# A change to a kernel

A Trainium2 kernel in raw Bass. Each change is traced through the code before it is run; then its result is given, and at the end why.

## The inputs

From the reference program:

~~~python
kernel_name = 'mk_gnn_preln_d1_gnn_r64_70a215'
_drawn_inputs = setup_inputs
def setup_inputs(seed: int=0):
    np.random.seed(seed)
    _w = jnp.asarray
    def _rec_inputs():
        import jax
        import jax.numpy as jnp
        _gk = jax.random.key(seed)
        x = -0.000202 + 1 * jax.random.normal(jax.random.fold_in(_gk, 1), (100000, 64), jnp.float32)
        _s = jax.random.randint(jax.random.fold_in(_gk, 2), (25000,), 0, 100000, jnp.int32)
        _d = jax.random.randint(jax.random.fold_in(_gk, 3), (25000,), 0, 100000, jnp.int32)
        _loop = jnp.arange(100000, dtype=jnp.int32)
        src = jnp.concatenate([_s, _d, _loop])
        dst = jnp.concatenate([_d, _s, _loop])
        _o = jnp.argsort(dst, stable=True)
        src = src[_o]
        dst = dst[_o]
        return (x, src, dst)
    x, src, dst = _rec_inputs()
    def _L0_gnn_setup():
        import jax, jax.numpy as jnp
        import numpy as np
        N = 100000
        D = 64
        H = 128
        E = 25000
        key = jax.random.key(seed)
        k_nodes, k_edges, k_w1, k_w2 = jax.random.split(key, 4)
        nodes = jax.random.normal(k_nodes, (N, D), dtype=jnp.float32)
        edges = jax.random.randint(k_edges, (E, 2), 0, N, dtype=jnp.int32)
        W1 = jax.random.normal(k_w1, (2 * D, H), dtype=jnp.float32) * (1.0 / np.sqrt(2 * D))
        b1 = jnp.zeros((H,), dtype=jnp.float32)
        W2 = jax.random.normal(k_w2, (H, D), dtype=jnp.float32) * (1.0 / np.sqrt(H))
        b2 = jnp.zeros((D,), dtype=jnp.float32)
        return {'nodes': nodes, 'edges': edges, 'W1': W1, 'b1': b1, 'W2': W2, 'b2': b2}
    _L0_gnn_all = _L0_gnn_setup()
    _L0_gnn_in = {k: v for k, v in _L0_gnn_all.items() if k in ('W1', 'b1', 'W2', 'b2')}
    del _L0_gnn_all
    return {'x': x, 'src': src, 'dst': dst, 'L0_gnn_W1': _L0_gnn_in['W1'], 'L0_gnn_b1': _L0_gnn_in['b1'], 'L0_gnn_W2': _L0_gnn_in['W2'], 'L0_gnn_b2': _L0_gnn_in['b2']}
def setup_inputs(seed=0):
    import zlib
    import numpy as np
    out = dict(_drawn_inputs(seed))
    spreads = {'L0_gnn_b1': (0.0, 0.1), 'L0_gnn_b2': (0.0, 0.1)}
    factors = {}
    for name, (base, spread) in spreads.items():
        noise = np.random.default_rng([zlib.crc32(name.encode()), seed]).standard_normal(out[name].shape)
        drawn = base * np.exp(spread * noise) if base else spread * noise
        out[name] = jnp.asarray(drawn.astype(out[name].dtype))
    for name, factor in factors.items():
        out[name] = (out[name] * factor).astype(out[name].dtype)
    return out
~~~

## The kernel

This version passes the check below. Parts that the changes do not touch are left out, as marked.

~~~python
from contextlib import ExitStack
import concourse.bass as bass
from concourse import mybir
F32 = mybir.dt.float32
BF16 = mybir.dt.bfloat16
I32 = mybir.dt.int32
ALU = mybir.AluOpType
ACT = mybir.ActivationFunctionType
AX = mybir.AxisListType
P = 128
BANK = 512
ENDS = 2
TILES = 2
SLOTS = TILES * ENDS
PER_ROUND = 2
PARTS = 3
EPS = 1e-5
FAR = 1 << 23
def gnn_layer(
    nc: bass.Bass,
    x: bass.AP,
    src: bass.AP,
# ... lines 23 to 28 left out
):
    N, D = x.shape
    E = src.shape[0]
    H = W1.shape[1]
    assert H == P and 2 * D == P
    ROUND = PER_ROUND * TILES
    COLS = -(-E // P)
    COLS += -COLS % ROUND
    LAST = E - (P - 1) * COLS
    assert 1 < LAST <= COLS
    BITS = COLS.bit_length()
    assert N << BITS < 1 << 31
    BLOCKS = -(-(COLS + 4 * TILES) * ENDS // P)
    WIDE = BLOCKS * P // ENDS
    R = 8
    CHUNK = P * R
    NCH = -(-N // CHUNK)
    NCH += NCH % 2
    OVER = NCH * CHUNK - N
    assert 0 <= OVER <= CHUNK
    LEAST = NCH + 2
    MOST = COLS // ROUND
    assert LEAST < MOST
    FILL = 25
    NF = N // (P * FILL)
    REST = N - NF * P * FILL
    REST_P = 32
    REST_R = REST // REST_P
    assert REST_P * REST_R == REST and REST_R <= FILL
    FC = 2
    FB = 3
    STEPS = (NCH - FC) // FC
    assert STEPS % FB == 0 and NCH % FC == 0
    acc = [nc.dram_tensor(f"accumulator_{n}", [N + P, D], F32).ap() for n in ("src", "dst")]
    dense = nc.dram_tensor("dense", [NCH * CHUNK, D], F32).ap()
    tile_rows = nc.dram_tensor("tile_rows", [WIDE * ENDS, P], F32).ap()
    with ExitStack() as ctx:
        def sb(name, shape, dt=F32):
            return ctx.enter_context(nc.sbuf_tensor(name, shape, dt))
        def sem(name):
            return ctx.enter_context(nc.semaphore(name))
        ident = sb("ident", [P, P])
        ones = sb("ones", [P, P])
        before = sb("before", [P, P], BF16)
        spare = sb("spare", [P, 1])
        column = sb("column", [P, COLS])
        eps = sb("eps", [P, 1])
        root_of = sb("root_of", [P, 1])
# ... lines 77 to 90 left out
        moves = sb("moves", [P, COLS], I32)
        edges = sb("edges", [P, WIDE, ENDS])
        turned_list = sb("turned_list", [P, BLOCKS, P])
        counts = sb("counts", [P, 2])
        kept = sb("kept", [P, 1])
        flags = sb("flags", [P, 4])
        zero_fill = sb("zero_fill", [P, FILL, D])
        b2_fill = sb("b2_fill", [P, FILL, D])
        rounds_f = sb("rounds_f", [1, 2])
        rounds_i = sb("rounds_i", [1, 2], I32)
        g_idx = [sb(f"g_idx{u}", [P, SLOTS], I32) for u in range(2)]
        s_idx = [sb(f"s_idx{u}", [P, SLOTS], I32) for u in range(2)]
        rows = [sb(f"rows{u}", [P, SLOTS, D]) for u in range(2)]
        upd = [sb(f"upd{u}", [P, SLOTS, D]) for u in range(2)]
        ends = [sb(f"ends{u}", [P, SLOTS, P]) for u in range(2)]
        same = [sb(f"same{u}", [P, SLOTS, P], BF16) for u in range(2)]
        same_b = sb("same_b", [P, SLOTS, P], BF16)
        dup = sb("dup", [P, SLOTS])
        away = sb("away", [P, SLOTS])
        e_sum = sb("e_sum", [P, SLOTS])
# ... lines 111 to 120 left out
        e_part = sb("e_part", [P, PARTS, SLOTS, D], BF16)
# ... lines 122 to 131 left out
        n_hid = sb("n_hid", [P, 2, BANK])
        n_out = sb("n_out", [P, R, D])
        fs = [sb(f"fs{b}", [P, FC, R, D]) for b in range(FB)]
        fd = [sb(f"fd{b}", [P, FC, R, D]) for b in range(FB)]
        fn = [sb(f"fn{b}", [P, FC, R, D]) for b in range(FB)]
        bank = [ctx.enter_context(nc.psum_tensor(f"bank{b}", [P, BANK], F32)) for b in range(8)]
        E_TURN, E_HID, E_MSG, E_UPD, N_TURN, N_HID, N_MSG = bank[0], bank[1], bank[2], bank[3], bank[4], bank[5:7], bank[7]
# ... lines 139 to 142 left out
        zeroed = sem("zeroed")
# ... lines 144 to 148 left out
        filled = sem("filled")
# ... lines 150 to 153 left out
        added = [sem(f"added_{n}") for n in ("src", "dst")]
        pool_steps = sem("pool_steps")
        scattered = sem("scattered")
        all_scattered = sem("all_scattered")
        ends_in = [sem(f"ends_in{u}") for u in range(2)]
        same_set = sem("same_set")
        before_set = sem("before_set")
        dup_set = sem("dup_set")
        away_set = sem("away_set")
        s_idx_set = sem("s_idx_set")
# ... lines 164 to 178 left out
        e_split_set = sem("e_split_set")
        e_upd_made = sem("e_upd_made")
        e_upd_set = sem("e_upd_set")
# ... lines 182 to 197 left out
        n_out_free = sem("n_out_free")
        f_in = [sem(f"f_in{b}") for b in range(FB)]
        f_stored = [sem(f"f_stored{b}") for b in range(FB)]
        f_summed = sem("f_summed")
        f_out_set = sem("f_out_set")
        COUNTED = 7
        FILL_MADE = COUNTED + 5
        KEPT = FILL_MADE + 4
        LISTED = KEPT + 3 + 4 * BITS + 7
        SETUP_DONE = LISTED + 3 + 1
        N_FILLS = 2 * (NF + 1)
        ALL_WEIGHTS = 16 * 6
        ALL_CONSTS = 6
        GROUPS = [list(range(b, min(b + 4, BLOCKS))) for b in range(0, BLOCKS, 4)]
        assert len(GROUPS) <= 6
        block = ctx.enter_context(nc.Block())
        def flat(a):
            return a.rearrange("p s d -> p (s d)")
        def each(a):
            return a.unsqueeze(2).to_broadcast([a.shape[0], a.shape[1], D])
        def columns(k, first):
            return flat(edges[:, bass.ds(k * ROUND + first, TILES), :])
        def more_rounds(engine):
            engine.wait_ge(rounds_set, 1)
            return engine.value_load(rounds_i[0:1, 0:1], min_val=0, max_val=MOST - LEAST)
        @block.sync
        def _(sp):
            sp.wait_ge(padded, 3)
            for raw, first in ((s_raw, src), (d_raw, dst)):
                for lo, hi in ((0, 112), (112, P - 1)):
                    sp.dma_start(raw[lo:hi, :], first[lo * COLS:hi * COLS].rearrange("(p n) -> p n", n=COLS)
                                 ).then_inc(lists_in, 16)
                sp.dma_start(raw[P - 1:P, 0:LAST], first[(P - 1) * COLS:E][None, :]).then_inc(lists_in, 16)
            for lo, hi in ((0, 112), (112, P - 1)):
                sp.dma_start(d_next[lo:hi, :], dst[lo * COLS + 1:hi * COLS + 1].rearrange("(p n) -> p n", n=COLS)
                             ).then_inc(lists_in, 16)
            sp.dma_start(d_next[P - 1:P, 0:LAST - 1], dst[(P - 1) * COLS + 1:E][None, :]).then_inc(lists_in, 16)
            def fill(i, what):
                for c in range(NF):
                    sp.dma_start(acc[i][c * P * FILL:(c + 1) * P * FILL, :].rearrange("(p r) d -> p r d", p=P),
                                 what[:]).then_inc(filled, 16)
                sp.dma_start(acc[i][NF * P * FILL:N, :].rearrange("(p r) d -> p r d", p=REST_P),
                             what[0:REST_P, 0:REST_R]).then_inc(filled, 16)
            sp.wait_ge(zeroed, 1)
            fill(1, zero_fill)
            sp.wait_ge(setup, FILL_MADE)
            fill(0, b2_fill)
            def load_ends(u, first_row):
                sp.dma_start(flat(ends[u][:]),
                             tile_rows[bass.ds(first_row, SLOTS), :].rearrange("s q -> (s q)").partition_broadcast(P)
                             ).then_inc(ends_in[u], 16)
            def load_x(first):
                sp.dma_start(nx[:], x[bass.ds(first, CHUNK), :].rearrange("(p r) d -> p r d", p=P)).then_inc(n_in, 16)
            def sp_round(k, load, old):
                for u in range(2):
                    sp.wait_ge(same_set, k * 2 + (u + 1))
                    load_ends(u, k * (ROUND * ENDS) + (u + 2) * SLOTS)
                if load:
                    sp.wait_ge(n_xh_set, k + 1)
                    load_x(k * CHUNK + (CHUNK - OVER))
                if old:
                    sp.wait_ge(n_out_set, k)
                    sp.dma_start(dense[bass.ds(k * CHUNK - CHUNK, CHUNK), :].rearrange("(p r) d -> p r d", p=P),
                                 n_out[:]).then_inc(n_stored, 16)
                    sp.wait_ge(n_stored, k * 16)
                    sp.sem_inc(n_out_free, 1)
# ... lines 264 to 274 left out
            with sp.Fori(NCH + 1, more + LEAST) as k:
                sp_round(k, False, False)
            sp.wait_ge(all_scattered, 1)
            def load_step(b, first):
                for to, whence, at in ((fs, acc[0], first), (fd, acc[1], first), (fn, dense, first + OVER)):
                    sp.dma_start(to[b][:], whence[bass.ds(at, FC * CHUNK), :].rearrange("(c p r) d -> p c r d", p=P, c=FC)
                                 ).then_inc(f_in[b], 16)
            for c in range(FC):
                start = c * CHUNK - OVER if c else 0
                for to, whence, at in ((fs, acc[0], start), (fd, acc[1], start), (fn, dense, c * CHUNK)):
                    sp.dma_start(to[0][:, c], whence[at:at + CHUNK, :].rearrange("(p r) d -> p r d", p=P)
                                 ).then_inc(f_in[0], 16)
            for t in range(1, FB):
                load_step(t, FC * t * CHUNK - OVER)
            with sp.Fori(1, STEPS // FB) as k:
                for b in range(FB):
                    sp.wait_ge(f_stored[b], k * 16 + (16 if b == 0 else 0))
                    load_step(b, k * (FC * FB * CHUNK) + (FC * b * CHUNK - OVER))
            sp.wait_ge(f_stored[0], 16 * (STEPS // FB + 1))
            load_step(0, FC * STEPS * CHUNK - OVER)
        @block.gpsimd
        def _(pool):
            nc.gpsimd.memset(zero_fill[:], 0.0).then_inc(zeroed, 1)
            nc.gpsimd.memset(ones[:], 1.0).then_inc(consts, 1)
            nc.gpsimd.memset(eps[:], EPS).then_inc(consts, 1)
            pool.wait_ge(consts, 1)
            nc.gpsimd.affine_select(out=ident[:], in_=ones[:], compare_op=ALU.is_equal, fill=0.0, base=0,
                                    pattern=[[-1, P]], channel_multiplier=1).then_inc(consts, 1)
            nc.gpsimd.affine_select(out=before[:], in_=ones[:], compare_op=ALU.is_gt, fill=0.0, base=0,
                                    pattern=[[-1, P]], channel_multiplier=1).then_inc(consts, 1)
            nc.gpsimd.iota(column[:], [[1, COLS]], base=0, channel_multiplier=0,
                           allow_small_or_imprecise_dtypes=True).then_inc(consts, 1)
            nc.gpsimd.iota(spare[:], [[0, 1]], base=N, channel_multiplier=1,
                           allow_small_or_imprecise_dtypes=True).then_inc(consts, 1)
            pool.wait_ge(zeroed, 1)
            for i in range(ENDS):
                pool.dma_start(acc[i][N:N + P, :], zero_fill[:, 0, :]).then_inc(added[i], 16)
            pool.sem_inc(scattered, 1)
            def gather(u, s):
                pool.indirect_dma_start(
                    out=rows[u][:, s, :], out_offset=None, in_=x[:, :],
                    in_offset=bass.IndirectOffsetOnAxis(ap=g_idx[u][:, s:s + 1], axis=0)).then_inc(gathered[u], 16)
            def scatter(u, s, done):
                pool.wait_ge(added[s % ENDS], done)
                pool.sem_inc(pool_steps, 1)
                pool.indirect_dma_start(
                    out=acc[s % ENDS][:, :],
                    out_offset=bass.IndirectOffsetOnAxis(ap=s_idx[u][:, s:s + 1], axis=0),
                    in_=upd[u][:, s, :], in_offset=None, compute_op=ALU.add).then_inc(added[s % ENDS], 16)
            def scatter_tile(u, t, k):
                if t == 0:
                    pool.wait_ge(e_upd_set, k * 2 + (u + 1))
                    pool.wait_ge(s_idx_set, k * 2 + (u + 1))
                    pool.sem_inc(pool_steps, 1)
                for end in range(ENDS):
                    scatter(u, ENDS * t + end, k * (16 * ROUND) + 16 * (u * TILES + t + 1))
                if t == 0:
                    pool.sem_inc(scattered, 1)
            more = more_rounds(pool)
            for i in range(3):
                pool.wait_ge(g_idx_set, i + 1)
                if i == 2:
                    pool.wait_ge(e_centred, 1)
                for s in range(SLOTS):
                    gather(i % 2, s)
            pool.wait_ge(filled, 16 * N_FILLS)
            with pool.Fori(0, more + (LEAST - 1)) as k:
                for u in range(2):
                    pool.wait_ge(g_idx_set, k * 2 + (u + 4))
                    pool.wait_ge(e_centred, k * 2 + (u + 2))
                    pool.sem_inc(pool_steps, 1)
                    for t in range(TILES):
                        for end in range(ENDS):
                            gather(1 - u, ENDS * t + end)
                        scatter_tile(u, t, k)
            for u in range(2):
                for t in range(TILES):
                    scatter_tile(u, t, more + (LEAST - 1))
            for i in range(ENDS):
                pool.wait_ge(added[i], more * (16 * ROUND) + 16 * (LEAST * ROUND + 1))
            pool.sem_inc(all_scattered, 1)
        @block.scalar
        def _(act):
# ... lines 358 to 374 left out
            def square_pair(m):
                act.wait_ge(e_centred, m)
                nc.scalar.activation(e_sq[:], e_cen[:], ACT.Square).then_inc(e_squared, 1)
            def root_pair(m):
                act.wait_ge(e_var_set, m)
                nc.scalar.activation(e_std[:], e_var[:], ACT.Sqrt, bias=eps[:], scale=1.0 / D).then_inc(e_std_set, 1)
            def turn_pair(m):
                act.wait_ge(e_turned, m)
                nc.scalar.copy(e_hT[:], E_TURN[:, 0:TILES * P]).then_inc(e_hT_set, 1)
            def part_pair(which, whole, ready, n):
                act.wait_ge(ready, n)
                nc.scalar.copy(e_part[:, which], whole[:]).then_inc(e_part_set, 1)
            def act_slot(u, k, new):
                n, m = k * 2 + (u + 1), k * 2 + (u + 2)
                square_pair(m)
                root_pair(m)
                act.wait_ge(e_hid_made, n)
                nc.scalar.activation(e_hid[:].rearrange("p e t n -> p (e t n)"), E_HID[:], ACT.Relu,
                                     bias=b1c[:]).then_inc(e_hid_set, 1)
                if new and u == 1:
                    act.wait_ge(n_turned, k + 1)
                    nc.scalar.copy(n_hT[:], N_TURN[:]).then_inc(n_hT_set, 1)
                turn_pair(m)
                if new and u == 0:
                    act.wait_ge(n_centred, k + 1)
                    nc.scalar.activation(n_sq[:], n_cen[:], ACT.Square).then_inc(n_squared, 1)
                part_pair(0, e_msg, e_msg_set, n)
                if new and u == 0:
                    act.wait_ge(n_var_set, k + 1)
                    nc.scalar.activation(n_std[:], n_var[:], ACT.Sqrt, bias=eps[:], scale=1.0 / D
                                         ).then_inc(n_std_set, 1)
                for half in range(2):
                    if new and u == 1:
                        act.wait_ge(n_hid_made, k * 2 + (half + 1))
                        nc.scalar.activation(n_hid[:, half], N_HID[half][:], ACT.Relu, bias=b1c[:]
                                             ).then_inc(n_hid_set, 1)
                    if half == 0:
                        part_pair(1, e_rest, e_rest_set, n)
                act.wait_ge(scattered, n)
                act.wait_ge(e_upd_made, n)
                nc.scalar.copy(flat(upd[u][:]), E_UPD[:, 0:SLOTS * D]).then_inc(e_upd_set, 1)
            more = more_rounds(act)
            square_pair(1)
            root_pair(1)
            turn_pair(1)
            for u in range(2):
                act_slot(u, 0, True)
            with act.Fori(1, NCH) as k:
                for u in range(2):
                    act_slot(u, k, True)
            with act.Fori(NCH, more + LEAST) as k:
                for u in range(2):
                    act_slot(u, k, False)
            def store_step(b, first, count):
                act.wait_ge(f_out_set, count)
                act.dma_start(out[bass.ds(first, FC * CHUNK), :].rearrange("(c p r) d -> p c r d", p=P, c=FC),
                              fs[b][:]).then_inc(f_stored[b], 16)
            act.wait_ge(f_out_set, 1)
            act.dma_start(out[0:CHUNK, :].rearrange("(p r) d -> p r d", p=P), fs[0][:, 0]).then_inc(f_stored[0], 16)
            act.wait_ge(f_stored[0], 16)
            act.dma_start(out[CHUNK - OVER:2 * CHUNK - OVER, :].rearrange("(p r) d -> p r d", p=P), fs[0][:, 1]
# ... lines 436 to 445 left out
        def _(dve):
            count = [0]
            def step(ins):
                count[0] += 1
                ins.then_inc(setup, 1)
                dve.wait_ge(setup, count[0])
# ... lines 452 to 492 left out
            step(nc.vector.tensor_scalar(shift_i[:], packed[:, BITS % 2], BITS, None, ALU.arith_shift_right))
            step(nc.vector.tensor_copy(edges[:, 0:COLS, 0], shift_i[:]))
            step(nc.vector.tensor_copy(edges[:, 0:COLS, 1], d_raw[:]))
            step(nc.vector.tensor_copy(flat(edges[:, COLS:, :]), spare[:].to_broadcast([P, (WIDE - COLS) * ENDS])))
            step(nc.vector.tensor_scalar(moves[:], column[:], kept[:, 0:1], None, ALU.is_ge))
            for e in range(ENDS):
                step(nc.vector.copy_predicated(edges[:, 0:COLS, e], moves[:], spare[:].to_broadcast([P, COLS])))
            assert count[0] == LISTED
            dve.wait_ge(sums, 2)
            step(nc.vector.tensor_reduce(rounds_f[:, 0:1], bank[6][0:1, 0:P], AX.X, ALU.max))
# ... lines 503 to 509 left out
            def prepare(u, cols):
                nc.vector.tensor_scalar(g_idx[u][:], cols, float(N - 1), None, ALU.min).then_inc(g_idx_set, 1)
            def centre_pair(u, m):
                nc.vector.tensor_reduce(e_sum[:], rows[u][:], AX.X, ALU.add).then_inc(e_summed, 1)
                dve.wait_ge(e_summed, m)
                nc.vector.scalar_tensor_tensor(out=e_cen[:], in0=each(e_sum[:]), scalar=-1.0 / D, in1=rows[u][:],
                                               op0=ALU.mult, op1=ALU.add).then_inc(e_centred, 1)
            def var_pair(m):
                dve.wait_ge(e_squared, m)
                nc.vector.tensor_reduce(e_var[:], e_sq[:], AX.X, ALU.add).then_inc(e_var_set, 1)
            def node_pair(m):
                dve.wait_ge(e_std_set, m)
                nc.vector.reciprocal(e_inv[:], e_std[:]).then_inc(e_inv_set, 1)
                dve.wait_ge(e_inv_set, m)
                nc.vector.scalar_tensor_tensor(out=e_h[:], in0=e_cen[:], scalar=0.0, in1=each(e_inv[:]),
                                               op0=ALU.max, op1=ALU.mult).then_inc(e_h_set, 1)
            def dve_slot(u, k, new, old):
                n, m = k * 2 + (u + 1), k * 2 + (u + 2)
                dve.wait_ge(gathered[1 - u], k * (16 * SLOTS) + 16 * SLOTS * (u + 1))
                centre_pair(1 - u, m)
                dve.wait_ge(ends_in[u], k * 16 + 16)
                nc.vector.tensor_tensor(same[u][:], ends[u][:],
                                        columns(k, u * TILES).unsqueeze(2).to_broadcast([P, SLOTS, P]),
                                        ALU.is_equal).then_inc(same_set, 1)
                var_pair(m)
                dve.wait_ge(same_set, n)
                nc.vector.tensor_tensor(same_b[:], same[u][:], before[:].unsqueeze(1).to_broadcast([P, SLOTS, P]),
                                        ALU.mult).then_inc(before_set, 1)
                dve.wait_ge(e_turned, n)
                node_pair(m)
                dve.wait_ge(before_set, n)
                nc.vector.tensor_reduce(dup[:], same_b[:], AX.X, ALU.add).then_inc(dup_set, 1)
                if new and u == 0:
                    dve.wait_ge(n_in, k * 16 + 16)
                    nc.vector.tensor_reduce(n_sum[:], nx[:], AX.X, ALU.add).then_inc(n_summed, 1)
                dve.wait_ge(dup_set, n)
                nc.vector.scalar_tensor_tensor(out=away[:], in0=dup[:], scalar=0.0,
                                               in1=spare[:].to_broadcast([P, SLOTS]),
                                               op0=ALU.is_gt, op1=ALU.mult).then_inc(away_set, 1)
                if new and u == 0:
                    dve.wait_ge(n_summed, k + 1)
                    nc.vector.scalar_tensor_tensor(out=n_cen[:], in0=each(n_sum[:]), scalar=-1.0 / D, in1=nx[:],
                                                   op0=ALU.mult, op1=ALU.add).then_inc(n_centred, 1)
                if old and u == 1:
                    dve.wait_ge(n_msg_made, k)
                    dve.wait_ge(n_out_free, k)
                    nc.vector.scalar_tensor_tensor(out=n_out[:], in0=N_MSG[:].rearrange("p (r d) -> p r d", r=R),
                                                   scalar=flags[:, 2:3], in1=n_xh[:], op0=ALU.mult,
                                                   op1=ALU.add).then_inc(n_out_set, 1)
                dve.wait_ge(away_set, n)
                dve.wait_ge(scattered, n)
                nc.vector.tensor_tensor(s_idx[u][:], columns(k, u * TILES), away[:], ALU.max).then_inc(s_idx_set, 1)
                prepare(1 - u, columns(k, (u + 3) * TILES))
                dve.wait_ge(e_msg_made, n)
                nc.vector.tensor_tensor(e_msg[:], E_MSG[:, 0:SLOTS * D].rearrange("p (s d) -> p s d", s=SLOTS),
                                        b2r[:].unsqueeze(1).to_broadcast([P, SLOTS, D]), ALU.add
                                        ).then_inc(e_msg_set, 1)
                if new and u == 0:
                    dve.wait_ge(n_squared, k + 1)
                    nc.vector.tensor_reduce(n_var[:], n_sq[:], AX.X, ALU.add).then_inc(n_var_set, 1)
                dve.wait_ge(e_msg_set, n)
                dve.wait_ge(e_part_set, k * 4 + (2 * u + 1))
                nc.vector.tensor_tensor(e_rest[:], e_msg[:], e_part[:, 0], ALU.subtract).then_inc(e_rest_set, 1)
                if new and u == 0:
                    dve.wait_ge(n_std_set, k + 1)
                    nc.vector.reciprocal(n_inv[:], n_std[:]).then_inc(n_inv_set, 1)
                    dve.wait_ge(n_inv_set, k + 1)
                    nc.vector.scalar_tensor_tensor(out=n_h[:], in0=n_cen[:], scalar=0.0, in1=each(n_inv[:]),
                                                   op0=ALU.max, op1=ALU.mult).then_inc(n_h_set, 1)
                if new and u == 1:
                    dve.wait_ge(n_h_set, k + 1)
                    nc.vector.tensor_tensor(n_xh[:], nx[:], n_h[:], ALU.add).then_inc(n_xh_set, 1)
                dve.wait_ge(e_rest_set, n)
                dve.wait_ge(e_part_set, k * 4 + (2 * u + 2))
                nc.vector.tensor_tensor(e_part[:, 2], e_rest[:], e_part[:, 1], ALU.subtract).then_inc(e_split_set, 1)
            more = more_rounds(dve)
            for i in range(3):
                if i == 2:
                    dve.wait_ge(gathered[0], 16 * SLOTS)
# ... lines 589 to 599 left out
            with dve.Fori(NCH + 1, more + LEAST) as k:
                for u in range(2):
                    dve_slot(u, k, False, False)
            def sum_step(b, landed, count):
                dve.wait_ge(f_in[b], landed)
                nc.vector.tensor_tensor(fs[b][:], fs[b][:], fd[b][:], ALU.add).then_inc(f_summed, 1)
                dve.wait_ge(f_summed, count)
                nc.vector.tensor_tensor(fs[b][:], fs[b][:], fn[b][:], ALU.add).then_inc(f_out_set, 1)
            for t in range(FB):
                sum_step(t, 96 if t == 0 else 48, t + 1)
            with dve.Fori(1, STEPS // FB) as k:
                for b in range(FB):
                    sum_step(b, k * 48 + (96 if b == 0 else 48), k * FB + (b + 1))
            sum_step(0, 48 * (STEPS // FB) + 96, STEPS + 1)
        @block.tensor
        def _(pe):
            pe.wait_ge(consts, ALL_CONSTS)
            pe.wait_ge(setup, COUNTED)
            nc.tensor.matmul(bank[7][:, 0:2], ones[:], counts[:], start=True, stop=True).then_inc(sums, 1)
            pe.wait_ge(setup, KEPT)
            nc.tensor.transpose(bank[6][0:1, 0:P], kept[:], ident[:]).then_inc(sums, 1)
            pe.wait_ge(setup, LISTED)
            for n, group in enumerate(GROUPS):
                for b in group:
# ... lines 624 to 629 left out
            def turn_pair(m):
                pe.wait_ge(e_h_set, m)
                for t in range(TILES):
                    last = nc.tensor.transpose(E_TURN[:, t * P:(t + 1) * P],
                                               flat(e_h[:, ENDS * t:ENDS * (t + 1), :]), ident[:])
                last.then_inc(e_turned, 1)
            def turn_chunk(k):
                pe.wait_ge(n_h_set, k + 1)
                for r in range(R // 2):
                    last = nc.tensor.transpose(N_TURN[:, r * P:(r + 1) * P], flat(n_h[:, 2 * r:2 * r + 2, :]), ident[:])
                last.then_inc(n_turned, 1)
            def hidden_chunk(k):
                pe.wait_ge(n_hT_set, k + 1)
                for half in range(2):
                    part = slice(half * D, half * D + D)
                    nc.tensor.matmul(N_HID[half][:], w1s[part, :], n_hT[part, :], start=True, stop=True
                                     ).then_inc(n_hid_made, 1)
            def message_chunk(k, half):
                pe.wait_ge(n_hid_set, k * 2 + (half - 1))
                for r in range(R // 2):
                    o = (2 * r + half) * D
                    last = nc.tensor.matmul(N_MSG[:, o:o + D], n_hid[:, half, r * P:(r + 1) * P], w2[:],
                                            start=True, stop=True)
                if half == 1:
                    last.then_inc(n_msg_made, 1)
            def pe_slot(u, k, new, old):
                n, m = k * 2 + (u + 1), k * 2 + (u + 2)
                pe.wait_ge(e_hT_set, n)
                for end, w in enumerate((w1, w1x)):
                    last = nc.tensor.matmul(E_HID[:, end * TILES * P:(end + 1) * TILES * P], w[:], e_hT[:],
                                            start=True, stop=True)
                last.then_inc(e_hid_made, 1)
                if old and u == 0:
                    message_chunk(k, 0)
                if new and u == 1:
                    turn_chunk(k)
                turn_pair(m)
                pe.wait_ge(e_hid_set, n)
                for t in range(TILES):
                    for end in range(ENDS):
                        s = ENDS * t + end
                        last = nc.tensor.matmul(E_MSG[:, s * D:(s + 1) * D], e_hid[:, end, t, :], w2[:],
                                                start=True, stop=True)
                last.then_inc(e_msg_made, 1)
                if old and u == 0:
                    message_chunk(k, 1)
                if new and u == 1:
                    hidden_chunk(k)
                pe.wait_ge(e_split_set, n)
                pe.wait_ge(same_set, n)
                for s in range(SLOTS):
                    for part in range(PARTS):
                        last = nc.tensor.matmul(E_UPD[:, s * D:(s + 1) * D], same[u][:, s, :], e_part[:, part, s, :],
                                                start=(part == 0), stop=(part == PARTS - 1))
                last.then_inc(e_upd_made, 1)
            more = more_rounds(pe)
            turn_pair(1)
            for u in range(2):
                pe_slot(u, 0, True, False)
            with pe.Fori(1, NCH) as k:
                for u in range(2):
                    pe_slot(u, k, True, True)
            for u in range(2):
                pe_slot(u, NCH, False, True)
            with pe.Fori(NCH + 1, more + LEAST) as k:
                for u in range(2):
                    pe_slot(u, k, False, False)
_INS = ["x", "src", "dst", "L0_gnn_W1", "L0_gnn_b1", "L0_gnn_W2", "L0_gnn_b2"]
def kernel(**inputs):
    import numpy as _np
    import concourse.bacc as _bacc
    from concourse import mybir as _mybir
    from concourse.bass_utils import run_bass_kernel_spmd as _run
    nc = _bacc.Bacc("TRN2", target_bir_lowering=False, num_devices=1)
    arrays, args = {}, []
    for name in _INS:
        a = _np.ascontiguousarray(inputs[name])
        arrays[f"in_{name}_dram"] = a
        args.append(nc.dram_tensor(f"in_{name}_dram", a.shape, _mybir.dt.from_np(a.dtype), kind="ExternalInput").ap())
    out = nc.dram_tensor("out_dram", arrays["in_x_dram"].shape, _mybir.dt.float32, kind="ExternalOutput").ap()
    gnn_layer(nc, *args, out)
    r = _run(nc, [arrays], core_ids=[0])
    return r.results[0]["out_dram"]
~~~

## The check

Each version is built for the chip and then run in the instruction-level simulator with its race detector on. The run must end, and the outputs must be finite and agree with the reference within bounds. A version can fail by a data race, a semaphore race, a deadlock, NaN or inf, wrong values, a read of memory that it has not written, or a refusal by the build. The simulator fills memory that was never written with NaN and refuses most reads of bytes that still belong to an earlier tile.

## Change 1, to the kernel above

~~~diff
--- before.py
+++ after.py
@@ -59,7 +59,7 @@
     FB = 3
     STEPS = (NCH - FC) // FC
     assert STEPS % FB == 0 and NCH % FC == 0
-    acc = [nc.dram_tensor(f"accumulator_{n}", [N + P, D], F32).ap() for n in ("src", "dst")]
+    acc = nc.dram_tensor("accumulator", [N + ENDS * P, D], F32).ap()
     dense = nc.dram_tensor("dense", [NCH * CHUNK, D], F32).ap()
     tile_rows = nc.dram_tensor("tile_rows", [WIDE * ENDS, P], F32).ap()
     with ExitStack() as ctx:
@@ -70,7 +70,7 @@
         ident = sb("ident", [P, P])
         ones = sb("ones", [P, P])
         before = sb("before", [P, P], BF16)
-        spare = sb("spare", [P, 1])
+        spare = sb("spare", [P, SLOTS])
         column = sb("column", [P, COLS])
         eps = sb("eps", [P, 1])
         root_of = sb("root_of", [P, 1])
@@ -94,7 +94,7 @@
         counts = sb("counts", [P, 2])
         kept = sb("kept", [P, 1])
         flags = sb("flags", [P, 4])
-        zero_fill = sb("zero_fill", [P, FILL, D])
+        zeros = sb("zeros", [P, ENDS, D])
         b2_fill = sb("b2_fill", [P, FILL, D])
         rounds_f = sb("rounds_f", [1, 2])
         rounds_i = sb("rounds_i", [1, 2], I32)
@@ -104,7 +104,7 @@
         upd = [sb(f"upd{u}", [P, SLOTS, D]) for u in range(2)]
         ends = [sb(f"ends{u}", [P, SLOTS, P]) for u in range(2)]
         same = [sb(f"same{u}", [P, SLOTS, P], BF16) for u in range(2)]
-        same_b = sb("same_b", [P, SLOTS, P], BF16)
+        seen = [sb(f"seen{u}", [P, TILES, 3, P], BF16) for u in range(2)]
         dup = sb("dup", [P, SLOTS])
         away = sb("away", [P, SLOTS])
         e_sum = sb("e_sum", [P, SLOTS])
@@ -132,7 +132,6 @@
         n_hid = sb("n_hid", [P, 2, BANK])
         n_out = sb("n_out", [P, R, D])
         fs = [sb(f"fs{b}", [P, FC, R, D]) for b in range(FB)]
-        fd = [sb(f"fd{b}", [P, FC, R, D]) for b in range(FB)]
         fn = [sb(f"fn{b}", [P, FC, R, D]) for b in range(FB)]
         bank = [ctx.enter_context(nc.psum_tensor(f"bank{b}", [P, BANK], F32)) for b in range(8)]
         E_TURN, E_HID, E_MSG, E_UPD, N_TURN, N_HID, N_MSG = bank[0], bank[1], bank[2], bank[3], bank[4], bank[5:7], bank[7]
@@ -157,7 +156,7 @@
         all_scattered = sem("all_scattered")
         ends_in = [sem(f"ends_in{u}") for u in range(2)]
         same_set = sem("same_set")
-        before_set = sem("before_set")
+        seen_set = sem("seen_set")
         dup_set = sem("dup_set")
         away_set = sem("away_set")
         s_idx_set = sem("s_idx_set")
@@ -198,14 +197,13 @@
         n_out_free = sem("n_out_free")
         f_in = [sem(f"f_in{b}") for b in range(FB)]
         f_stored = [sem(f"f_stored{b}") for b in range(FB)]
-        f_summed = sem("f_summed")
         f_out_set = sem("f_out_set")
         COUNTED = 7
         FILL_MADE = COUNTED + 5
         KEPT = FILL_MADE + 4
         LISTED = KEPT + 3 + 4 * BITS + 7
         SETUP_DONE = LISTED + 3 + 1
-        N_FILLS = 2 * (NF + 1)
+        N_FILLS = NF + 1
         ALL_WEIGHTS = 16 * 6
         ALL_CONSTS = 6
         GROUPS = [list(range(b, min(b + 4, BLOCKS))) for b in range(0, BLOCKS, 4)]
@@ -217,6 +215,12 @@
             return a.unsqueeze(2).to_broadcast([a.shape[0], a.shape[1], D])
         def columns(k, first):
             return flat(edges[:, bass.ds(k * ROUND + first, TILES), :])
+        def by_tile(a):
+            return a[:].rearrange("p (t e) q -> p t e q", e=ENDS)
+        def by_tile_column(k, first):
+            return edges[:, bass.ds(k * ROUND + first, TILES), :]
+        def by_end(a, end):
+            return a[:].rearrange("p (t e) -> p t e", e=ENDS)[:, :, end]
         def more_rounds(engine):
             engine.wait_ge(rounds_set, 1)
             return engine.value_load(rounds_i[0:1, 0:1], min_val=0, max_val=MOST - LEAST)
@@ -232,16 +236,12 @@
                 sp.dma_start(d_next[lo:hi, :], dst[lo * COLS + 1:hi * COLS + 1].rearrange("(p n) -> p n", n=COLS)
                              ).then_inc(lists_in, 16)
             sp.dma_start(d_next[P - 1:P, 0:LAST - 1], dst[(P - 1) * COLS + 1:E][None, :]).then_inc(lists_in, 16)
-            def fill(i, what):
-                for c in range(NF):
-                    sp.dma_start(acc[i][c * P * FILL:(c + 1) * P * FILL, :].rearrange("(p r) d -> p r d", p=P),
-                                 what[:]).then_inc(filled, 16)
-                sp.dma_start(acc[i][NF * P * FILL:N, :].rearrange("(p r) d -> p r d", p=REST_P),
-                             what[0:REST_P, 0:REST_R]).then_inc(filled, 16)
-            sp.wait_ge(zeroed, 1)
-            fill(1, zero_fill)
             sp.wait_ge(setup, FILL_MADE)
-            fill(0, b2_fill)
+            for c in range(NF):
+                sp.dma_start(acc[c * P * FILL:(c + 1) * P * FILL, :].rearrange("(p r) d -> p r d", p=P),
+                             b2_fill[:]).then_inc(filled, 16)
+            sp.dma_start(acc[NF * P * FILL:N, :].rearrange("(p r) d -> p r d", p=REST_P),
+                         b2_fill[0:REST_P, 0:REST_R]).then_inc(filled, 16)
             def load_ends(u, first_row):
                 sp.dma_start(flat(ends[u][:]),
                              tile_rows[bass.ds(first_row, SLOTS), :].rearrange("s q -> (s q)").partition_broadcast(P)
@@ -276,12 +276,12 @@
                 sp_round(k, False, False)
             sp.wait_ge(all_scattered, 1)
             def load_step(b, first):
-                for to, whence, at in ((fs, acc[0], first), (fd, acc[1], first), (fn, dense, first + OVER)):
+                for to, whence, at in ((fs, acc, first), (fn, dense, first + OVER)):
                     sp.dma_start(to[b][:], whence[bass.ds(at, FC * CHUNK), :].rearrange("(c p r) d -> p c r d", p=P, c=FC)
                                  ).then_inc(f_in[b], 16)
             for c in range(FC):
                 start = c * CHUNK - OVER if c else 0
-                for to, whence, at in ((fs, acc[0], start), (fd, acc[1], start), (fn, dense, c * CHUNK)):
+                for to, whence, at in ((fs, acc, start), (fn, dense, c * CHUNK)):
                     sp.dma_start(to[0][:, c], whence[at:at + CHUNK, :].rearrange("(p r) d -> p r d", p=P)
                                  ).then_inc(f_in[0], 16)
             for t in range(1, FB):
@@ -294,7 +294,7 @@
             load_step(0, FC * STEPS * CHUNK - OVER)
         @block.gpsimd
         def _(pool):
-            nc.gpsimd.memset(zero_fill[:], 0.0).then_inc(zeroed, 1)
+            nc.gpsimd.memset(zeros[:], 0.0).then_inc(zeroed, 1)
             nc.gpsimd.memset(ones[:], 1.0).then_inc(consts, 1)
             nc.gpsimd.memset(eps[:], EPS).then_inc(consts, 1)
             pool.wait_ge(consts, 1)
@@ -304,30 +304,30 @@
                                     pattern=[[-1, P]], channel_multiplier=1).then_inc(consts, 1)
             nc.gpsimd.iota(column[:], [[1, COLS]], base=0, channel_multiplier=0,
                            allow_small_or_imprecise_dtypes=True).then_inc(consts, 1)
-            nc.gpsimd.iota(spare[:], [[0, 1]], base=N, channel_multiplier=1,
+            nc.gpsimd.iota(spare[:], [[0, TILES], [P, ENDS]], base=N, channel_multiplier=1,
                            allow_small_or_imprecise_dtypes=True).then_inc(consts, 1)
             pool.wait_ge(zeroed, 1)
-            for i in range(ENDS):
-                pool.dma_start(acc[i][N:N + P, :], zero_fill[:, 0, :]).then_inc(added[i], 16)
+            for end in range(ENDS):
+                pool.dma_start(acc[N + end * P:N + (end + 1) * P, :], zeros[:, end, :]).then_inc(added[end], 16)
             pool.sem_inc(scattered, 1)
             def gather(u, s):
                 pool.indirect_dma_start(
                     out=rows[u][:, s, :], out_offset=None, in_=x[:, :],
                     in_offset=bass.IndirectOffsetOnAxis(ap=g_idx[u][:, s:s + 1], axis=0)).then_inc(gathered[u], 16)
-            def scatter(u, s, done):
-                pool.wait_ge(added[s % ENDS], done)
-                pool.sem_inc(pool_steps, 1)
-                pool.indirect_dma_start(
-                    out=acc[s % ENDS][:, :],
-                    out_offset=bass.IndirectOffsetOnAxis(ap=s_idx[u][:, s:s + 1], axis=0),
-                    in_=upd[u][:, s, :], in_offset=None, compute_op=ALU.add).then_inc(added[s % ENDS], 16)
             def scatter_tile(u, t, k):
                 if t == 0:
                     pool.wait_ge(e_upd_set, k * 2 + (u + 1))
                     pool.wait_ge(s_idx_set, k * 2 + (u + 1))
                     pool.sem_inc(pool_steps, 1)
+                done = k * (16 * ROUND) + 16 * (u * TILES + t + 1)
                 for end in range(ENDS):
-                    scatter(u, ENDS * t + end, k * (16 * ROUND) + 16 * (u * TILES + t + 1))
+                    pool.wait_ge(added[end], done)
+                pool.sem_inc(pool_steps, 1)
+                for end in range(ENDS):
+                    s = ENDS * t + end
+                    pool.indirect_dma_start(
+                        out=acc[:, :], out_offset=bass.IndirectOffsetOnAxis(ap=s_idx[u][:, s:s + 1], axis=0),
+                        in_=upd[u][:, s, :], in_offset=None, compute_op=ALU.add).then_inc(added[end], 16)
                 if t == 0:
                     pool.sem_inc(scattered, 1)
             more = more_rounds(pool)
@@ -384,7 +384,11 @@
             def part_pair(which, whole, ready, n):
                 act.wait_ge(ready, n)
                 nc.scalar.copy(e_part[:, which], whole[:]).then_inc(e_part_set, 1)
-            def act_slot(u, k, new):
+            def sum_pair(v, m):
+                act.wait_ge(scattered, m)
+                act.wait_ge(e_upd_made, m)
+                nc.scalar.copy(flat(upd[v][:]), E_UPD[:, 0:SLOTS * D]).then_inc(e_upd_set, 1)
+            def act_slot(u, k, new, first=False):
                 n, m = k * 2 + (u + 1), k * 2 + (u + 2)
                 square_pair(m)
                 root_pair(m)
@@ -394,6 +398,8 @@
                 if new and u == 1:
                     act.wait_ge(n_turned, k + 1)
                     nc.scalar.copy(n_hT[:], N_TURN[:]).then_inc(n_hT_set, 1)
+                if not first:
+                    sum_pair(1 - u, k * 2 + u)
                 turn_pair(m)
                 if new and u == 0:
                     act.wait_ge(n_centred, k + 1)
@@ -410,21 +416,19 @@
                                              ).then_inc(n_hid_set, 1)
                     if half == 0:
                         part_pair(1, e_rest, e_rest_set, n)
-                act.wait_ge(scattered, n)
-                act.wait_ge(e_upd_made, n)
-                nc.scalar.copy(flat(upd[u][:]), E_UPD[:, 0:SLOTS * D]).then_inc(e_upd_set, 1)
             more = more_rounds(act)
             square_pair(1)
             root_pair(1)
             turn_pair(1)
             for u in range(2):
-                act_slot(u, 0, True)
+                act_slot(u, 0, True, first=(u == 0))
             with act.Fori(1, NCH) as k:
                 for u in range(2):
                     act_slot(u, k, True)
             with act.Fori(NCH, more + LEAST) as k:
                 for u in range(2):
                     act_slot(u, k, False)
+            sum_pair(1, more * PER_ROUND + LEAST * PER_ROUND)
             def store_step(b, first, count):
                 act.wait_ge(f_out_set, count)
                 act.dma_start(out[bass.ds(first, FC * CHUNK), :].rearrange("(c p r) d -> p c r d", p=P, c=FC),
@@ -493,10 +497,10 @@
             step(nc.vector.tensor_scalar(shift_i[:], packed[:, BITS % 2], BITS, None, ALU.arith_shift_right))
             step(nc.vector.tensor_copy(edges[:, 0:COLS, 0], shift_i[:]))
             step(nc.vector.tensor_copy(edges[:, 0:COLS, 1], d_raw[:]))
-            step(nc.vector.tensor_copy(flat(edges[:, COLS:, :]), spare[:].to_broadcast([P, (WIDE - COLS) * ENDS])))
+            step(nc.vector.tensor_copy(flat(edges[:, COLS:, :]), spare[:, 0:1].to_broadcast([P, (WIDE - COLS) * ENDS])))
             step(nc.vector.tensor_scalar(moves[:], column[:], kept[:, 0:1], None, ALU.is_ge))
             for e in range(ENDS):
-                step(nc.vector.copy_predicated(edges[:, 0:COLS, e], moves[:], spare[:].to_broadcast([P, COLS])))
+                step(nc.vector.copy_predicated(edges[:, 0:COLS, e], moves[:], spare[:, 0:1].to_broadcast([P, COLS])))
             assert count[0] == LISTED
             dve.wait_ge(sums, 2)
             step(nc.vector.tensor_reduce(rounds_f[:, 0:1], bank[6][0:1, 0:P], AX.X, ALU.max))
@@ -532,19 +536,24 @@
                                         columns(k, u * TILES).unsqueeze(2).to_broadcast([P, SLOTS, P]),
                                         ALU.is_equal).then_inc(same_set, 1)
                 var_pair(m)
+                nc.vector.tensor_tensor(seen[u][:, :, 2], by_tile(ends[u])[:, :, 0],
+                                        by_tile_column(k, u * TILES)[:, :, 1].unsqueeze(2).to_broadcast([P, TILES, P]),
+                                        ALU.is_equal).then_inc(seen_set, 1)
                 dve.wait_ge(same_set, n)
-                nc.vector.tensor_tensor(same_b[:], same[u][:], before[:].unsqueeze(1).to_broadcast([P, SLOTS, P]),
-                                        ALU.mult).then_inc(before_set, 1)
+                nc.vector.tensor_tensor(seen[u][:, :, 0:2], by_tile(same[u]),
+                                        before[:].unsqueeze(1).unsqueeze(1).to_broadcast([P, TILES, ENDS, P]),
+                                        ALU.mult).then_inc(seen_set, 1)
                 dve.wait_ge(e_turned, n)
                 node_pair(m)
-                dve.wait_ge(before_set, n)
-                nc.vector.tensor_reduce(dup[:], same_b[:], AX.X, ALU.add).then_inc(dup_set, 1)
+                dve.wait_ge(seen_set, k * 4 + (2 * u + 2))
+                nc.vector.tensor_reduce(by_end(dup, 0), seen[u][:, :, 0], AX.X, ALU.add).then_inc(dup_set, 1)
+                nc.vector.tensor_reduce(by_end(dup, 1), seen[u][:, :, 1:3].rearrange("p t c q -> p t (c q)"), AX.X,
+                                        ALU.add).then_inc(dup_set, 1)
                 if new and u == 0:
                     dve.wait_ge(n_in, k * 16 + 16)
                     nc.vector.tensor_reduce(n_sum[:], nx[:], AX.X, ALU.add).then_inc(n_summed, 1)
-                dve.wait_ge(dup_set, n)
-                nc.vector.scalar_tensor_tensor(out=away[:], in0=dup[:], scalar=0.0,
-                                               in1=spare[:].to_broadcast([P, SLOTS]),
+                dve.wait_ge(dup_set, k * 4 + (2 * u + 2))
+                nc.vector.scalar_tensor_tensor(out=away[:], in0=dup[:], scalar=0.0, in1=spare[:],
                                                op0=ALU.is_gt, op1=ALU.mult).then_inc(away_set, 1)
                 if new and u == 0:
                     dve.wait_ge(n_summed, k + 1)
@@ -556,9 +565,6 @@
                     nc.vector.scalar_tensor_tensor(out=n_out[:], in0=N_MSG[:].rearrange("p (r d) -> p r d", r=R),
                                                    scalar=flags[:, 2:3], in1=n_xh[:], op0=ALU.mult,
                                                    op1=ALU.add).then_inc(n_out_set, 1)
-                dve.wait_ge(away_set, n)
-                dve.wait_ge(scattered, n)
-                nc.vector.tensor_tensor(s_idx[u][:], columns(k, u * TILES), away[:], ALU.max).then_inc(s_idx_set, 1)
                 prepare(1 - u, columns(k, (u + 3) * TILES))
                 dve.wait_ge(e_msg_made, n)
                 nc.vector.tensor_tensor(e_msg[:], E_MSG[:, 0:SLOTS * D].rearrange("p (s d) -> p s d", s=SLOTS),
@@ -582,6 +588,9 @@
                 dve.wait_ge(e_rest_set, n)
                 dve.wait_ge(e_part_set, k * 4 + (2 * u + 2))
                 nc.vector.tensor_tensor(e_part[:, 2], e_rest[:], e_part[:, 1], ALU.subtract).then_inc(e_split_set, 1)
+                dve.wait_ge(away_set, n)
+                dve.wait_ge(scattered, n)
+                nc.vector.tensor_tensor(s_idx[u][:], columns(k, u * TILES), away[:], ALU.max).then_inc(s_idx_set, 1)
             more = more_rounds(dve)
             for i in range(3):
                 if i == 2:
@@ -600,17 +609,15 @@
             with dve.Fori(NCH + 1, more + LEAST) as k:
                 for u in range(2):
                     dve_slot(u, k, False, False)
-            def sum_step(b, landed, count):
+            def sum_step(b, landed):
                 dve.wait_ge(f_in[b], landed)
-                nc.vector.tensor_tensor(fs[b][:], fs[b][:], fd[b][:], ALU.add).then_inc(f_summed, 1)
-                dve.wait_ge(f_summed, count)
                 nc.vector.tensor_tensor(fs[b][:], fs[b][:], fn[b][:], ALU.add).then_inc(f_out_set, 1)
             for t in range(FB):
-                sum_step(t, 96 if t == 0 else 48, t + 1)
+                sum_step(t, 64 if t == 0 else 32)
             with dve.Fori(1, STEPS // FB) as k:
                 for b in range(FB):
-                    sum_step(b, k * 48 + (96 if b == 0 else 48), k * FB + (b + 1))
-            sum_step(0, 48 * (STEPS // FB) + 96, STEPS + 1)
+                    sum_step(b, k * 32 + (64 if b == 0 else 32))
+            sum_step(0, 32 * (STEPS // FB) + 64)
         @block.tensor
         def _(pe):
             pe.wait_ge(consts, ALL_CONSTS)
@@ -652,7 +659,21 @@
                                             start=True, stop=True)
                 if half == 1:
                     last.then_inc(n_msg_made, 1)
-            def pe_slot(u, k, new, old):
+            def sum_pair(v, k, n):
+                pe.wait_ge(e_split_set, n)
+                pe.wait_ge(same_set, n)
+                pe.wait_ge(seen_set, k * 4 + (2 * v + 2))
+                for t in range(TILES):
+                    src_s, dst_s = ENDS * t, ENDS * t + 1
+                    for s, terms in ((src_s, ((same[v][:, src_s, :], src_s), (seen[v][:, t, 2, :], dst_s))),
+                                     (dst_s, ((same[v][:, dst_s, :], dst_s),))):
+                        for i, (shares, whose) in enumerate(terms):
+                            for part in range(PARTS):
+                                last = nc.tensor.matmul(E_UPD[:, s * D:(s + 1) * D], shares, e_part[:, part, whose, :],
+                                                        start=(i == 0 and part == 0),
+                                                        stop=(i == len(terms) - 1 and part == PARTS - 1))
+                last.then_inc(e_upd_made, 1)
+            def pe_slot(u, k, new, old, first=False):
                 n, m = k * 2 + (u + 1), k * 2 + (u + 2)
                 pe.wait_ge(e_hT_set, n)
                 for end, w in enumerate((w1, w1x)):
@@ -661,6 +682,8 @@
                 last.then_inc(e_hid_made, 1)
                 if old and u == 0:
                     message_chunk(k, 0)
+                if not first:
+                    sum_pair(1 - u, k - 1 if u == 0 else k, k * 2 + u)
                 if new and u == 1:
                     turn_chunk(k)
                 turn_pair(m)
@@ -675,17 +698,10 @@
                     message_chunk(k, 1)
                 if new and u == 1:
                     hidden_chunk(k)
-                pe.wait_ge(e_split_set, n)
-                pe.wait_ge(same_set, n)
-                for s in range(SLOTS):
-                    for part in range(PARTS):
-                        last = nc.tensor.matmul(E_UPD[:, s * D:(s + 1) * D], same[u][:, s, :], e_part[:, part, s, :],
-                                                start=(part == 0), stop=(part == PARTS - 1))
-                last.then_inc(e_upd_made, 1)
             more = more_rounds(pe)
             turn_pair(1)
             for u in range(2):
-                pe_slot(u, 0, True, False)
+                pe_slot(u, 0, True, False, first=(u == 0))
             with pe.Fori(1, NCH) as k:
                 for u in range(2):
                     pe_slot(u, k, True, True)
@@ -694,6 +710,7 @@
             with pe.Fori(NCH + 1, more + LEAST) as k:
                 for u in range(2):
                     pe_slot(u, k, False, False)
+            sum_pair(1, more + (LEAST - 1), more * PER_ROUND + LEAST * PER_ROUND)
 _INS = ["x", "src", "dst", "L0_gnn_W1", "L0_gnn_b1", "L0_gnn_W2", "L0_gnn_b2"]
 def kernel(**inputs):
     import numpy as _np
~~~

### Trace

1. The diff, hunk by hunk.
- `acc`: two DRAM tensors of N+P rows become one of N+2P rows.
- `spare`: [P,1] becomes [P,SLOTS]; `zero_fill` becomes `zeros`; `same_b` becomes the double-buffered `seen[u]` [P,2,3,P] BF16; `fd` is gone.
- Semaphores: `before_set` becomes `seen_set`, `f_summed` goes, `N_FILLS` halves.
- Helpers `by_tile`, `by_tile_column`, `by_end` are new.
- SP: one fill with `b2_fill`; the final loads lose `fd`.
- Pool: `spare` iota, zeroing of spare rows, `scatter_tile` waits on both `added` and then issues both ends.
- ACT: the `E_UPD` copy moves into the following slot as `sum_pair`.
- DVE: new `seen` instructions, two `dup` reduces, `s_idx` moved to the slot's end, one final add.
- PE: `E_UPD` matmuls move to the next slot and gain a cross term.

2. Fills and final counts. N=100000 gives NF=31, REST=800, REST_R=25, so 32 fills, and `N_FILLS = NF + 1` = 32. Each final step now loads two tensors: 32 per step, 64 for the split first step. `sum_step(t, 64 if t == 0 else 32)` matches, and a later trip waits `k*32` plus the same. One add per step increments `f_out_set`, as before. The removed `wait_ge(zeroed, 1)` went with the fill that read the zeros; Pool keeps its own before the spare rows. Consistent.

3. Can src and dst scatters of one tile hit one row? `seen[...,2][p,q]` is src[q]==dst[p]. A dst is sent away when an earlier dst or any src equals it, and the src row then gains that share through the matmul with `seen[v][:, t, 2, :]`, whose output index is q. Spare rows are N+p for src and N+128+p for dst, by the iota `[[0, TILES], [P, ENDS]]`. A padding edge has both ends N+p; its dst equals a src, so `max` takes it to N+128+p. The largest index, N+255, lies inside `N + ENDS * P`. Rows are distinct within a tile.

4. Order between tiles: `done` for k=0,u=0,t=0 is 16 (the zeroing); for t=1 it is 32; for k=1 it is 80. Both `added` semaphores are awaited before either scatter is issued. The Trainium skill's DMA page says an accumulate must wait for an earlier DMA's semaphore on the same bytes; these waits do so.

5. PE/ACT shift. With n=2k+u+1, slot n handles pair n-1. For u=0, k=1: `sum_pair(1, 0, 2)` awaits `e_split_set` 2 and `seen_set` 4, which is two increments per pair. For u=1, k=0: `sum_pair(0, 0, 1)` awaits 1 and 2. After the loops, the last pair is summed with n = 2(more+LEAST). Counts agree.

6. Is `e_part` overwritten while PE reads pair n-1? ACT's slot n runs `act.wait_ge(e_upd_made, m)` with m=n-1 before `part_pair(0, ...)`, and DVE writes part 2 only after `e_part_set` of slot n. Ordered. `same[1-u]` and `seen[1-u]` are next written in DVE slot n+1, after DVE slot n awaited `e_part_set`, itself after `e_upd_made` n-1. Ordered. `E_UPD` is rewritten for pair n-1 only after `e_hT_set` n, which ACT posts after copying pair n-2.

7. Deadlock? DVE slot n ends on `scattered` n, which needs Pool to issue tile 0 of pair n-1. That needs `g_idx_set` n+2 and `s_idx_set` n-1 (DVE slot n-1) and `e_upd_set` n-1. ACT reaches the latter in slot n after `e_centred` n+1, posted at the start of DVE slot n; PE reaches `e_upd_made` n-1 with `e_split_set` n-1. `prepare` comes before the new position of the wait. There is no cycle.

8. The new read of `ends[u]`. The DVE order is now:
- `tensor_tensor(same[u][:], ends[u][:], ...).then_inc(same_set, 1)`
- `var_pair(m)`, holding `dve.wait_ge(e_squared, m)` and a reduce
- `tensor_tensor(seen[u][:, :, 2], by_tile(ends[u])[:, :, 0], ...).then_inc(seen_set, 1)`

Who overwrites `ends[u]`? SP, in the untouched `sp_round`: `sp.wait_ge(same_set, k * 2 + (u + 1))` and then `load_ends(u, ...)`, a broadcast DMA over all of `ends[u]`. Does anything hold SP until `seen_set`? No printed SP line names `seen_set`.

9. By hand, in the final loop where `sp_round(k, False, False)` is fully printed, u=0. DVE completes the `same` instruction and `same_set` becomes 2k+1. SP's wait is `k*2+1`, so it passes, and SP issues the DMA into `ends[0]`. DVE may still be held at `e_squared` or in the `e_var` reduce, and only afterwards reads `ends[0][:, 0]` and `[:, 2]` for `seen`. The reader has posted nothing that the writer awaited. Could another SP wait delay the load? For u=0 in a later trip SP has previously awaited only `same_set` for u=1 of the trip before, a smaller count. For u=1 the wait 2k+2 has the same shape. Old code read `ends[u]` once, in the very instruction that signals `same_set`; the added second reader is uncovered.

10. Would latency hide it? The DMA page's fixed cost of about 2 µs does not order anything, and between this DVE read and SP's load a race detector needs a semaphore path. If the load lands first, `seen` compares with the next pair's src list, which also gives wrong sums and clashing rows. Lines 264 to 274 hold SP's other round calls, but the printed loop alone suffices.

11. Remaining operands. The second `dup` reduce merges c and q, contiguous in `seen`. The `seen` stationary operand and `e_part` are both BF16. `by_tile_column` only indexes the dynamic slice already in use. Nothing is illegal on the printed lines.

12. Weighing. The one fault is the write of `ends[u]` by SP's DMA, unordered with the DVE read for `seen[u][:, :, 2]`. The missing order holds in every round from the first reload, ahead of any comparison of outputs. Forecast: a data race on `ends[u]`; wrong values would be only its consequence.

Verdict before the run: it fails with a data race (chance of passing: 4 in 100).

### Result

The version failed with a data race.

~~~text
RaceCondition: Single-core race (core 0)
READ(ends0) without proper synchronization with prior op WRITE(ends0) that updates ends_in0 to 32, but this READ only waited on ends_in0 >= 16. The prior op is SDMA packets on HWDGE queue of SP (qSPDynamicHW) engines 0,1,2,3,4,5,6,7,8,9,10,11,12,13,14,15 (#44 on engine 0).
Prior Instruction I-111 :  SP DMACopy wait:S[same_set]>=1 out=[dt.float32@ends0_set:[[512, 128], [1, 512]]] in=[dt.float32@tile_rows_set+1024:[[0, 128], [1, 512]]] queue=qSPDynamicHW mode=Copy oob_is_err=True cce_op=AluOpType.bypass single_packet=False ant_dge_precooked=True  update:S[ends_in0]+=16
Current Instruction I-965 : DVE TensorTensor out=[dt.bfloat16@seen0_set+256:[[768, 128], [384, 2], [1, 128]]] in=[dt.float32@ends0_set:[[512, 128], [256, 2], [1, 128]], dt.float32@edges_set+1:[[2432, 128], [2, 2], [0, 128]]] op=AluOpType.is_equal  update:S[seen_set]++1
~~~

## Trying a fix

Steps 8 and 9 found it. I-111 is `load_ends` released by `same_set` >= 1, raising `ends_in0` to 32; I-965 is the `seen0` comparison, reading `ends0` on the older 16. SP must also await `seen_set`; its one printed `sp_round` covers both buffers.

~~~diff
--- before.py
+++ after.py
@@ -252,4 +252,5 @@
                 for u in range(2):
                     sp.wait_ge(same_set, k * 2 + (u + 1))
+                    sp.wait_ge(seen_set, k * 4 + (2 * u + 2))
                     load_ends(u, k * (ROUND * ENDS) + (u + 2) * SLOTS)
                 if load:
~~~

Count `k * 4 + (2 * u + 2)` includes both `seen` instructions of the slot, so every reader of `ends[u]` has finished before the reload. Neither instruction depends on that reload, so no cycle arises. The remaining risk is a fault hidden behind this early race, chiefly the two scatters of a tile now in flight together on one `acc`; their rows are distinct, which favours a pass. Chance of passing: 88 in 100.

The patched version passed the check.

The pass confirms that the added wait closes the race and lets the run end; the patched version was not run on a chip. It adds more order than needed: only the first of the slot's two `seen_set` increments belongs to a read of `ends[u]`, so `k * 4 + (2 * u + 1)` would do. It gives up the reload's overlap with `var_pair` and both `seen` instructions. `dve_slot` could be mended instead, with that read ahead of the `same` compare. The smaller count `k * 4 + (2 * u + 1)` was not run.

## Why change 1 failed

The deciding rule is from the code and the message: the signal that frees a buffer must come after its last reader. Before the change one DVE instruction both read `ends[u]` and posted `same_set`, so SP's wait covered it. A chip could be harmed: the refill may land first, since the DMA page puts ordering in a semaphore wait and the refill waits on nothing that the read posts. No run on a chip shows wrong values.

The trace in hindsight. Steps 8 and 9 decided it and hold. Step 10 has one false detail: "the next pair's src list". `load_ends` for u=0, k=0 starts at row (0+2)*4 = 8, and at 4 rows per pair that is the pair two further on, the same u of the next round. Step 9 worked in the final loop, since the calls of the earlier rounds are left out; the run shows the race already in the first round. Step 5's counts and step 7's absence of a cycle are borne out by the pass of the patched version, which leaves the PE and ACT waits alone and adds one wait to SP.

To carry over. When a change adds a reader of a buffer that a DMA or another engine refills, check that what the refill waits on comes after every read, whether the last reader posts it or something ordered after all the readers does.
